# First version of a four-layer residual GNN kernel (mean aggregation, Laplacian ODE step, decay-ranked aggregation, Poincaré layer) with hand-placed semaphores on all five engines

A Trainium2 kernel in raw Bass, reviewed for correctness before it was run.

## The reference

~~~python
import numpy as np
import jax
import jax.numpy as jnp
def _softmax(x, axis=-1):
    return jax.nn.softmax(x, axis=axis)
def _gelu(x):
    return jax.nn.gelu(x, approximate=True)
def _silu(x):
    return jax.nn.silu(x)
def _sigmoid(x):
    return jax.nn.sigmoid(x)
def _layernorm(x, axis=-1, eps=1e-05):
    m = jnp.mean(x, axis=axis, keepdims=True)
    v = jnp.var(x, axis=axis, keepdims=True)
    return (x - m) / jnp.sqrt(v + eps)
def _scatter_add(tgt, idx, src, axis=0):
    return tgt.at[idx].add(src)
def _segment_sum(src, seg, n):
    return jax.ops.segment_sum(src, seg, n)
kernel_name = 'mk_adj_resnorm_d4_adj_r2_917f06'
def setup_inputs(seed: int=0):
    np.random.seed(seed)
    _w = jnp.asarray
    def _rec_inputs():
        import jax
        import jax.numpy as jnp
        _gk = jax.random.key(seed)
        x = -0.000929 + 1 * jax.random.normal(jax.random.fold_in(_gk, 1), (2048, 64), jnp.float32)
        _a = jax.random.bernoulli(jax.random.fold_in(_gk, 2), 0.000976562, (2048, 2048))
        _a = jnp.logical_or(_a, jnp.swapaxes(_a, -1, -2))
        _a = jnp.logical_or(_a, jnp.eye(2048, dtype=bool))
        _af = _a.astype(jnp.float32)
        adj = _af
        return (x, adj)
    x, adj = _rec_inputs()
    def _L0_gnn_setup():
        import jax, jax.numpy as jnp
        import numpy as np
        N, D_IN, D_OUT = (8192, 64, 64)
        AVG_DEG = 32.0
        L2_EPS = 1e-12
        key = jax.random.key(seed)
        kx, ka, kw, kb = jax.random.split(key, 4)
        X = jax.random.normal(kx, (N, D_IN), dtype=jnp.float32)
        adj = (jax.random.uniform(ka, (N, N)) < AVG_DEG / N).astype(jnp.float32)
        bound = 1.0 / np.sqrt(2 * D_IN)
        W = jax.random.uniform(kw, (2 * D_IN, D_OUT), dtype=jnp.float32, minval=-bound, maxval=bound)
        b = jax.random.uniform(kb, (D_OUT,), dtype=jnp.float32, minval=-bound, maxval=bound)
        return {'X': X, 'adj': adj, 'W': W, 'b': b}
    _L0_gnn_all = _L0_gnn_setup()
    _L0_gnn_in = {k: v for k, v in _L0_gnn_all.items() if k in ('W', 'b')}
    del _L0_gnn_all
    def _L1_gnn_setup():
        import jax, jax.numpy as jnp
        import numpy as np
        N, D, H = (8192, 64, 128)
        GAIN = 0.2
        key = jax.random.key(seed)
        ks = jax.random.split(key, 6)
        X = jax.random.normal(ks[0], (N, D), dtype=jnp.float32)
        t = jax.random.uniform(ks[1], (1,), dtype=jnp.float32)
        Wt = jax.random.uniform(ks[2], (N, N), dtype=jnp.float32)
        B = GAIN * jnp.eye(D, dtype=jnp.float32) + 0.01 * jax.random.normal(ks[3], (D, D), dtype=jnp.float32)
        W1 = jax.random.normal(ks[4], (D + 1, H), dtype=jnp.float32) * (1.0 / np.sqrt(D + 1))
        b1 = jnp.zeros((H,), dtype=jnp.float32)
        W2 = jax.random.normal(ks[5], (H, D), dtype=jnp.float32) * (1.0 / np.sqrt(H))
        b2 = jnp.zeros((D,), dtype=jnp.float32)
        return {'X': X, 't': t, 'Wt': Wt, 'B': B, 'W1': W1, 'b1': b1, 'W2': W2, 'b2': b2}
    _L1_gnn_all = _L1_gnn_setup()
    _L1_gnn_in = {k: v for k, v in _L1_gnn_all.items() if k in ('t', 'B', 'W1', 'b1', 'W2', 'b2')}
    del _L1_gnn_all
    def _L2_gnn_setup():
        import jax, jax.numpy as jnp
        import numpy as np
        N, D_IN, D_OUT = (4096, 64, 64)
        MAX_NEIGH = 100
        DECAY = 0.5
        key = jax.random.key(seed)
        k1, k2, k3, k4 = jax.random.split(key, 4)
        stdv = 1.0 / np.sqrt(D_OUT)
        inputs = {'input': jax.random.normal(k1, (N, D_IN), dtype=jnp.float32), 'adj': jax.random.randint(k2, (N, N), 0, 2).astype(jnp.float32), 'weight': jax.random.uniform(k3, (D_IN, D_OUT), minval=-stdv, maxval=stdv, dtype=jnp.float32), 'bias': jax.random.uniform(k4, (D_OUT,), minval=-stdv, maxval=stdv, dtype=jnp.float32)}
        return inputs
    _L2_gnn_all = _L2_gnn_setup()
    _L2_gnn_in = {k: v for k, v in _L2_gnn_all.items() if k in ('weight', 'bias')}
    del _L2_gnn_all
    def _L3_gnn_setup():
        import jax, jax.numpy as jnp
        import numpy as np
        EPS = 1e-08
        def poincare_expmap(v, c):
            sc = jnp.sqrt(c)
            norm = jnp.linalg.norm(v, axis=-1, keepdims=True)
            norm = jnp.clip(norm, 0.0, 10.0)
            return jnp.tanh(sc * norm) * v / (sc * norm + EPS)
        def poincare_logmap(y, c):
            sc = jnp.sqrt(c)
            norm = jnp.linalg.norm(y, axis=-1, keepdims=True)
            norm = jnp.clip(norm, 0.0, 0.999)
            return jnp.arctanh(sc * norm) * y / (sc * norm + EPS)
        key = jax.random.key(seed)
        k1, k2, k3 = jax.random.split(key, 3)
        N, F, U = (8192, 64, 64)
        x = jax.random.normal(k1, (N, F), dtype=jnp.float32)
        adj = jax.random.uniform(k2, (N, N), dtype=jnp.float32)
        kernel = jax.random.normal(k3, (F, U), dtype=jnp.float32)
        kernel = kernel / (jnp.linalg.norm(kernel, axis=0, keepdims=True) + EPS)
        bias = jnp.zeros((U,), dtype=jnp.float32)
        return {'x': x, 'adj': adj, 'kernel': kernel, 'bias': bias}
    _L3_gnn_all = _L3_gnn_setup()
    _L3_gnn_in = {k: v for k, v in _L3_gnn_all.items() if k in ('kernel', 'bias')}
    del _L3_gnn_all
    return {'x': x, 'adj': adj, 'L0_gnn_W': _L0_gnn_in['W'], 'L0_gnn_b': _L0_gnn_in['b'], 'L1_gnn_t': _L1_gnn_in['t'], 'L1_gnn_B': _L1_gnn_in['B'], 'L1_gnn_W1': _L1_gnn_in['W1'], 'L1_gnn_b1': _L1_gnn_in['b1'], 'L1_gnn_W2': _L1_gnn_in['W2'], 'L1_gnn_b2': _L1_gnn_in['b2'], 'L2_gnn_weight': _L2_gnn_in['weight'], 'L2_gnn_bias': _L2_gnn_in['bias'], 'L3_gnn_kernel': _L3_gnn_in['kernel'], 'L3_gnn_bias': _L3_gnn_in['bias']}
def reference(x, adj, L0_gnn_W, L0_gnn_b, L1_gnn_t, L1_gnn_B, L1_gnn_W1, L1_gnn_b1, L1_gnn_W2, L1_gnn_b2, L2_gnn_weight, L2_gnn_bias, L3_gnn_kernel, L3_gnn_bias):
    import jax
    import jax.numpy as jnp
    def _L0_gnn_ref(X, adj, W, b):
        import jax, jax.numpy as jnp
        import numpy as np
        N, D_IN, D_OUT = (8192, 64, 64)
        AVG_DEG = 32.0
        L2_EPS = 1e-12
        deg = jnp.clip(jnp.sum(adj, axis=1, keepdims=True) + 1.0, 1.0, None)
        h_neigh = (adj @ X + X) / deg
        concat = jnp.concatenate([X, h_neigh], axis=1)
        z = concat @ W + b
        out = jax.nn.relu(z)
        norm = jnp.linalg.norm(out, axis=1, keepdims=True)
        return out / jnp.maximum(norm, L2_EPS)
    def _L1_gnn_ref(X, t, Wt, B, W1, b1, W2, b2):
        import jax, jax.numpy as jnp
        import numpy as np
        N, D, H = (8192, 64, 128)
        GAIN = 0.2
        n = X.shape[0]
        tcol = jnp.broadcast_to(t.reshape(1, 1), (n, 1))
        h = jnp.tanh(jnp.concatenate([X, tcol], axis=1) @ W1 + b1)
        u_intra = h @ W2 + b2
        XB = X @ B.T
        u_comm = Wt @ XB - jnp.sum(Wt, axis=1, keepdims=True) * XB
        return u_intra + u_comm
    def _L2_gnn_ref(input, adj, weight, bias):
        import jax, jax.numpy as jnp
        import numpy as np
        N, D_IN, D_OUT = (4096, 64, 64)
        MAX_NEIGH = 100
        DECAY = 0.5
        support = input @ weight
        mask = (adj != 0).astype(support.dtype)
        rank = jnp.cumsum(mask, axis=1)
        deg = rank[:, -1:]
        k = jnp.minimum(deg, float(MAX_NEIGH))
        pos = rank - (deg - k)
        w = mask * jnp.where(pos > 0, DECAY ** (k - pos), 0.0)
        out = w @ support + bias
        return out
    def _L3_gnn_ref(x, adj, kernel, bias):
        import jax, jax.numpy as jnp
        import numpy as np
        EPS = 1e-08
        def poincare_expmap(v, c):
            sc = jnp.sqrt(c)
            norm = jnp.linalg.norm(v, axis=-1, keepdims=True)
            norm = jnp.clip(norm, 0.0, 10.0)
            return jnp.tanh(sc * norm) * v / (sc * norm + EPS)
        def poincare_logmap(y, c):
            sc = jnp.sqrt(c)
            norm = jnp.linalg.norm(y, axis=-1, keepdims=True)
            norm = jnp.clip(norm, 0.0, 0.999)
            return jnp.arctanh(sc * norm) * y / (sc * norm + EPS)
        c = 1.0
        x_proj = poincare_expmap(x, c)
        support = adj @ x_proj
        out = poincare_logmap(support, c)
        return out @ kernel + bias
    x = _layernorm(x + _L0_gnn_ref(x, adj, L0_gnn_W, L0_gnn_b), axis=-1)
    x = _layernorm(x + _L1_gnn_ref(x, L1_gnn_t, adj, L1_gnn_B, L1_gnn_W1, L1_gnn_b1, L1_gnn_W2, L1_gnn_b2), axis=-1)
    x = _layernorm(x + _L2_gnn_ref(x, adj, L2_gnn_weight, L2_gnn_bias), axis=-1)
    x = _layernorm(x + _L3_gnn_ref(x, adj, L3_gnn_kernel, L3_gnn_bias), axis=-1)
    return x
_drawn_inputs = setup_inputs
def setup_inputs(seed=0):
    import zlib
    import numpy as np
    out = dict(_drawn_inputs(seed))
    spreads = {'L1_gnn_b1': (0.0, 0.1), 'L1_gnn_b2': (0.0, 0.1), 'L3_gnn_bias': (0.0, 0.1)}
    factors = {}
    for name, (base, spread) in spreads.items():
        noise = np.random.default_rng([zlib.crc32(name.encode()), seed]).standard_normal(out[name].shape)
        drawn = base * np.exp(spread * noise) if base else spread * noise
        out[name] = jnp.asarray(drawn.astype(out[name].dtype))
    for name, factor in factors.items():
        out[name] = (out[name] * factor).astype(out[name].dtype)
    return out
~~~

## The kernel

A first version; none has passed the check yet.

The kernel keeps the whole 2048×2048 adjacency on chip as transposed bf16 and runs four graph layers over it, each followed by a residual and a layer norm. Node features are split into fp16 high and low parts so that neighbour sums run at 16-bit matmul speed with nearly fp32 accuracy. The decay weights of the third layer are built as bf16 bit patterns by a running PSUM count of later neighbours. PE, ACT, DVE, Pool and SP work on chunks of 512 rows, with one semaphore per handover, so that neighbouring chunks and layers overlap.

~~~python
from contextlib import ExitStack
import numpy as np
import concourse.bass as bass
from concourse import mybir
ALU = mybir.AluOpType
ACT = mybir.ActivationFunctionType
AX_X = mybir.AxisListType.X
F32 = mybir.dt.float32
F16 = mybir.dt.float16
BF16 = mybir.dt.bfloat16
I32 = mybir.dt.int32
I16 = mybir.dt.int16
RMAX = bass.bass_isa.ReduceOp.max
P = 128
QD = 32
NQ = P // QD
CW = 512
NEIGHBOURS = 100
LN_EPS = 1e-5
WCOLS = {"WA": 64, "WB": 64, "W1": 128, "W2": 64, "BT": 64, "WL2": 64, "KI": 128,
         "b0": 64, "b1": 64, "b2": 64, "b3": 64, "w1t": 1, "h_bias": 1, "t": 1}
CCOLS = {"ident": P, "own": P, "past": P, "quads": P, "block": P, "ones": 1}
def column_ranges(widths):
    at, out = 0, {}
    for name, w in widths.items():
        out[name] = (at, at + w)
        at += w
    return out, at
def gnn_kernel(nc, x, adj, wpack, cpack, out):
    N, D = x.shape
    NB = N // P
    NE = N // CW
    NR = NB // NE
    QROWS = N // NQ
    PIECES = NE * NQ
    SLOTS = 4
    H = WCOLS["W1"]
    WR, WTOT = column_ranges(WCOLS)
    CR, CTOT = column_ranges(CCOLS)
    STEP = float(P)
    PART_SCALE = [None, 4096.0, 4096.0, 16384.0]
    SUM_SCALE = [None, 1 / 4096.0, 2.0 ** (127 - NEIGHBOURS) / 4096.0, 1 / 16384.0]
    with ExitStack() as ctx:
        def sb(name, shape, dt):
            return ctx.enter_context(nc.sbuf_tensor(name, shape, dt))
        def psum(name, shape, dt):
            return ctx.enter_context(nc.psum_tensor(name, shape, dt))
        def sem(name):
            return ctx.enter_context(nc.semaphore(name))
        stage = sb("stage", [P, SLOTS, NR, QROWS], F32)
        AT = sb("AT", [P, NB, NE, CW], BF16)
        WT = sb("WT", [P, NB, NE, CW], I16)
        XP = sb("XP", [P, 2, NB, 2 * D], F16)
        X = sb("X", [P, NB, D], F32)
        XB = sb("XB", [P, NR, D], F32)
        weights = sb("weights", [P, WTOT], F32)
        cb = sb("cb", [P, CTOT], BF16)
        diag = sb("diag", [P, NB, P], F16)
        sumA = sb("sumA", [P, 2, NR, P], BF16)
        sumB = sb("sumB", [P, 2, NR // 2, P], BF16)
        later = sb("later", [P, NE, CW], BF16)
        sumC = sb("sumC", [P, P], BF16)
        total = sb("total", [P, NE, NR, NQ, QD], BF16)
        sum_sb = sb("sum_sb", [P, 2, CW], F32)
        xt_sb = sb("xt_sb", [P, 2, CW], F32)
        hid = sb("hid", [P, 2, CW], F32)
        consts = hid[:].rearrange("p a n -> p (a n)")[:, 0:CTOT]
        t = sb("t", [P, NR, D], F32)
        u = sb("u", [P, NR, D], F32)
        sm = sb("sm", [P, 24, NR], F32)
        rdeg = sb("rdeg", [P, NB], F32)
        ndeg = sb("ndeg", [P, NB], F32)
        xs = sb("xs", [P, 8], F32)
        psS = [psum(f"psS{i}", [P, CW], F32) for i in range(2)]
        psC = [psum(f"psC{i}", [P, CW], F32) for i in range(2)]
        psN = [psum(f"psN{i}", [P, CW], F32) for i in range(2)]
        psX = psum("psX", [P, CW], F32)
        psH = psum("psH", [P, CW], F32)
        x_loaded = sem("x_loaded")
        consts_loaded = sem("consts_loaded")
        weights_loaded = sem("weights_loaded")
        filled = [sem(f"filled{i}") for i in range(SLOTS)]
        transposed = sem("transposed")
        cb_ready = sem("cb_ready")
        h_bias_ready = sem("h_bias_ready")
        xmax_ready = sem("xmax_ready")
        xmax_all = sem("xmax_all")
        scale_ready = sem("scale_ready")
        pool_step = sem("pool_step")
        sums_ready = sem("sums_ready")
        parts_ready = sem("parts_ready")
        deg_ready = sem("deg_ready")
        deg_taken = sem("deg_taken")
        diag_ready = sem("diag_ready")
        chain_ready = sem("chain_ready")
        chain_taken = sem("chain_taken")
        sum_ready = sem("sum_ready")
        sum_taken = sem("sum_taken")
        xt_ready = sem("xt_ready")
        xt_taken = sem("xt_taken")
        hid_ready = sem("hid_ready")
        hid_taken = sem("hid_taken")
        dense_ready = sem("dense_ready")
        dense_taken = sem("dense_taken")
        square_ready = sem("square_ready")
        x_ready = sem("x_ready")
        xb_ready = sem("xb_ready")
        dve_step = sem("dve_step")
        norm_ready = sem("norm_ready")
        tanh_ready = sem("tanh_ready")
        atanh_in = sem("atanh_in")
        ln_ready = sem("ln_ready")
        stored = sem("stored")
        def W(name):
            return weights[:, WR[name][0]:WR[name][1]]
        def C(name):
            return cb[:, CR[name][0]:CR[name][1]]
        def layer_chunk(l, e):
            return NE * l + e
        def parts_count(l, e):
            return 1 if l == 0 else 2 + layer_chunk(l - 1, e)
        def over_rows(row):
            if row.shape[1] == NR:
                return row.unsqueeze(2).to_broadcast([P, NR, D])
            return row.unsqueeze(1).to_broadcast([P, NR, D])
        def by_block(chunk):
            return chunk.rearrange("p (Q r b) -> p r Q b", Q=NQ, r=NR)
        CHAIN = NB // 2
        def chain_block(bank, k):
            return (NB - 1 if bank == 0 else CHAIN - 1) - k
        block = ctx.enter_context(nc.Block())
        @block.sync
        def _(sp):
            xd = x.rearrange("(q c b) f -> q b c f", q=NQ, b=QD)
            for q in range(NQ):
                sp.dma_start(X[QD * q:QD * (q + 1)], xd[q]).then_inc(x_loaded, 16)
            sp.dma_start(consts, cpack).then_inc(consts_loaded, 16)
            ad = adj.rearrange("(Q e r b) (q j) -> e Q q b r j", Q=NQ, e=NE, r=NR, q=NQ)
            for m in range(PIECES):
                if m >= SLOTS:
                    sp.wait_ge(transposed, m - SLOTS + 1)
                for q in range(NQ):
                    sp.dma_start(stage[QD * q:QD * (q + 1), m % SLOTS], ad[m // NQ, m % NQ, q]
                                 ).then_inc(filled[m % SLOTS], 16)
                if m == 1:
                    sp.dma_start(weights[:], wpack).then_inc(weights_loaded, 16)
            od = out.rearrange("(q c b) f -> q b c f", q=NQ, b=QD)
            for e in range(NE):
                sp.wait_ge(x_ready, layer_chunk(3, e) + 1)
                for q in range(NQ):
                    sp.dma_start(od[q][:, NR * e:NR * (e + 1)],
                                 X[QD * q:QD * (q + 1), NR * e:NR * (e + 1)]).then_inc(stored, 16)
            sp.wait_ge(stored, 16 * NE * NQ)
        @block.gpsimd
        def _(pool):
            steps = [0]
            def step(ins):
                steps[0] += 1
                ins.then_inc(pool_step, 1)
                pool.wait_ge(pool_step, steps[0])
            pool.wait_ge(xmax_ready, 1)
            nc.gpsimd.partition_all_reduce(xs[:, 1:2], xs[:, 0:1], P, RMAX).then_inc(xmax_all, 1)
            def piece_sums(m):
                e, Q = m // NQ, m % NQ
                cols = slice(P * Q, P * (Q + 1))
                at = AT[:, :, e, cols].rearrange("p (h c) n -> p h c n", h=2)
                pool.wait_ge(transposed, m + 1)
                half = NR
                step(nc.gpsimd.tensor_tensor(sumA[:], at[:, :, 0:half], at[:, :, half:2 * half], ALU.add))
                step(nc.gpsimd.tensor_tensor(sumB[:], sumA[:, :, 0:2], sumA[:, :, 2:4], ALU.add))
                step(nc.gpsimd.tensor_tensor(sumC[:], sumB[:, 0, 0], sumB[:, 0, 1], ALU.add))
                step(nc.gpsimd.tensor_tensor(later[:, e, cols], sumB[:, 1, 0], sumB[:, 1, 1], ALU.add))
                nc.gpsimd.tensor_tensor(total[:, e, :, Q], sumC[:].rearrange("p (r b) -> p r b", r=NR),
                                        later[:, e, cols].rearrange("p (r b) -> p r b", r=NR),
                                        ALU.add).then_inc(sums_ready, 1)
            def diagonals(e):
                pool.wait_ge(deg_taken, e + 1)
                for r in range(NR):
                    c = NR * e + r
                    last = nc.gpsimd.tensor_scalar(diag[:, c], C("ident"),
                                                   ndeg[:, c:c + 1], None, ALU.mult)
                last.then_inc(diag_ready, 1)
            def residual(l, e):
                pool.wait_ge(x_ready, layer_chunk(l - 1, e) + 1)
                if layer_chunk(l, e) > NE:
                    pool.wait_ge(dense_taken, layer_chunk(l, e))
                if l == 1 and e == 0:
                    pool.wait_ge(weights_loaded, 16)
                nc.gpsimd.tensor_tensor(XB[:], X[:, NR * e:NR * (e + 1)], over_rows(W(f"b{l}")),
                                        ALU.add).then_inc(xb_ready, 1)
            for e in range(NE):
                for Q in range(NQ):
                    piece_sums(NQ * e + Q)
                if e >= 1:
                    diagonals(e - 1)
            diagonals(NE - 1)
            for l in range(1, 4):
                for e in range(NE):
                    residual(l, e)
        @block.scalar
        def _(act):
            def take_sum(l, e):
                i = layer_chunk(l, e)
                act.wait_ge(sum_ready, i + 1)
                if i >= 2:
                    act.wait_ge(dense_ready, i - 1)
                if l == 0 and e == 0:
                    act.wait_ge(scale_ready, 1)
                scale = xs[:, 3:4] if l == 0 else SUM_SCALE[l]
                nc.scalar.activation(sum_sb[:, i % 2].rearrange("p (r Q b) -> p r Q b", r=NR, Q=NQ),
                                     by_block(psS[i % 2][:]), ACT.Copy, scale=scale).then_inc(sum_taken, 1)
            def take_xt(l, e):
                j = layer_chunk(l, e)
                act.wait_ge(xt_ready, j + 1)
                if l == 0 and e >= 2:
                    act.wait_ge(dense_ready, j - 1)
                if l == 1:
                    if e < 2:
                        act.wait_ge(dense_ready, j - 1)
                    else:
                        act.wait_ge(hid_ready, e - 1)
                scale = xs[:, 3:4] if l == 0 else SUM_SCALE[1]
                nc.scalar.activation(xt_sb[:, j % 2], psX[:], ACT.Copy, scale=scale).then_inc(xt_taken, 1)
            def take_chain(n):
                act.wait_ge(chain_ready, n + 1)
                e, k, bank = n // NB, n % NB // 2, n % 2
                nc.scalar.activation(WT[:, chain_block(bank, k), e], psC[bank][:], ACT.Relu
                                     ).then_inc(chain_taken, 1)
            def take_hidden(e):
                act.wait_ge(hid_ready, e + 1)
                if e == 0:
                    act.wait_ge(h_bias_ready, 1)
                if e >= 2:
                    act.wait_ge(dense_ready, layer_chunk(1, e - 2) + 1)
                nc.scalar.activation(hid[:, e % 2], psH[:], ACT.Tanh, bias=W("h_bias")).then_inc(hid_taken, 1)
            def norm_tanh(e):
                act.wait_ge(norm_ready, e + 1)
                nc.scalar.activation(sm[:, 9], sm[:, 8], ACT.Tanh).then_inc(tanh_ready, 1)
            def squares_and_logs(e):
                i = layer_chunk(3, e)
                act.wait_ge(dense_ready, i + 1)
                if e >= 1:
                    act.wait_ge(atanh_in, e)
                y = psN[i % 2][:].rearrange("p (r f) -> p r f", r=NR)[:, :, D:2 * D]
                nc.scalar.activation(u[:], y, ACT.Square).then_inc(square_ready, 1)
                act.wait_ge(atanh_in, e + 1)
                nc.scalar.activation(sm[:, 12:14], sm[:, 10:12], ACT.Ln).then_inc(ln_ready, 1)
            for e in range(NE):
                take_sum(0, e)
                take_xt(0, e)
                for n in range(NB * e, NB * (e + 1)):
                    take_chain(n)
            take_xt(1, 0)
            take_xt(1, 1)
            take_hidden(0)
            take_sum(1, 0)
            take_sum(1, 1)
            take_hidden(1)
            take_xt(1, 2)
            take_sum(1, 2)
            take_hidden(2)
            take_xt(1, 3)
            take_sum(1, 3)
            take_hidden(3)
            for e in range(2):
                take_sum(2, e)
            norm_tanh(0)
            take_sum(2, 2)
            norm_tanh(1)
            take_sum(2, 3)
            norm_tanh(2)
            norm_tanh(3)
            for e in range(NE):
                take_sum(3, e)
                if e >= 1:
                    squares_and_logs(e - 1)
            squares_and_logs(NE - 1)
        @block.vector
        def _(dve):
            steps = [0]
            def step(ins):
                steps[0] += 1
                ins.then_inc(dve_step, 1)
                dve.wait_ge(dve_step, steps[0])
            def transposes(m):
                e, Q = m // NQ, m % NQ
                dve.wait_ge(filled[m % SLOTS], 16 * NQ * (m // SLOTS + 1))
                src = stage[:, m % SLOTS].rearrange("p r j -> p (r j)").bitcast(BF16)[:, 1::2]
                nc.vector.transpose(
                    AT[:, :, e, P * Q:P * (Q + 1)].rearrange("p c (r b) -> p r c b", r=NR),
                    src.rearrange("p (r c a) -> p r c a", r=NR, a=QD)).then_inc(transposed, 1)
            def rsqrt(to, v, s):
                step(nc.vector.tensor_scalar(sm[:, s].bitcast(I32), v.bitcast(I32), 1, None,
                                             ALU.logical_shift_right))
                step(nc.vector.tensor_scalar(to.bitcast(I32), sm[:, s].bitcast(I32), -1.0, 1597463007.0,
                                             ALU.mult, ALU.add))
                for _ in range(3):
                    step(nc.vector.tensor_tensor(sm[:, s], to, to, ALU.mult))
                    step(nc.vector.scalar_tensor_tensor(sm[:, s], sm[:, s], -0.5, v, ALU.mult, ALU.mult))
                    step(nc.vector.scalar_tensor_tensor(to, sm[:, s], 1.5, to, ALU.add, ALU.mult))
            def layer_norm(l, e):
                Xe = X[:, NR * e:NR * (e + 1)]
                step(nc.vector.tensor_reduce(sm[:, 0], t[:], AX_X, ALU.add))
                step(nc.vector.scalar_tensor_tensor(t[:], over_rows(sm[:, 0]), -1.0 / D, t[:],
                                                    ALU.mult, ALU.add))
                step(nc.vector.tensor_tensor(u[:], t[:], t[:], ALU.mult))
                step(nc.vector.tensor_reduce(sm[:, 2], u[:], AX_X, ALU.add))
                step(nc.vector.tensor_scalar(sm[:, 3], sm[:, 2], 1.0 / D, LN_EPS, ALU.mult, ALU.add))
                rsqrt(sm[:, 4], sm[:, 3], 5)
                nc.vector.tensor_tensor(Xe, t[:], over_rows(sm[:, 4]), ALU.mult).then_inc(x_ready, 1)
                dve.wait_ge(x_ready, layer_chunk(l, e) + 1)
            def split(l, e, rows, scale):
                parts = XP[:, l % 2, NR * e:NR * (e + 1)]
                step(nc.vector.tensor_scalar(parts[:, :, 0:D], rows, scale, None, ALU.mult))
                nc.vector.scalar_tensor_tensor(parts[:, :, D:2 * D], rows, scale, parts[:, :, 0:D],
                                               ALU.mult, ALU.subtract).then_inc(parts_ready, 1)
            def take_degrees(e):
                dve.wait_ge(deg_ready, e + 1)
                cs = slice(NR * e, NR * (e + 1))
                step(nc.vector.tensor_scalar(rdeg[:, cs], psH[:, cs], 1.0, 1.0, ALU.add, ALU.max))
                step(nc.vector.reciprocal(rdeg[:, cs], rdeg[:, cs]))
                nc.vector.tensor_scalar(ndeg[:, cs], psH[:, cs], -1.0, None, ALU.mult).then_inc(deg_taken, 1)
            def finish0(e):
                z = psN[e % 2][:].rearrange("p (k r f) -> p k r f", k=2, r=NR)
                Xe = X[:, NR * e:NR * (e + 1)]
                dve.wait_ge(dense_ready, e + 1)
                step(nc.vector.tensor_tensor(t[:], z[:, 1], over_rows(rdeg[:, NR * e:NR * (e + 1)]), ALU.mult))
                nc.vector.tensor_tensor(t[:], t[:], z[:, 0], ALU.add).then_inc(dense_taken, 1)
                dve.wait_ge(dense_taken, e + 1)
                step(nc.vector.tensor_tensor(t[:], t[:], over_rows(W("b0")), ALU.add))
                step(nc.vector.scalar_tensor_tensor(u[:], t[:], 0.0, t[:], ALU.max, ALU.mult))
                step(nc.vector.tensor_reduce(sm[:, 0], u[:], AX_X, ALU.add))
                step(nc.vector.tensor_scalar(sm[:, 1], sm[:, 0], 1e-24, None, ALU.max))
                rsqrt(sm[:, 2], sm[:, 1], 5)
                step(nc.vector.scalar_tensor_tensor(t[:], t[:], 0.0, over_rows(sm[:, 2]), ALU.max, ALU.mult))
                step(nc.vector.tensor_tensor(t[:], t[:], Xe, ALU.add))
                layer_norm(0, e)
                split(1, e, Xe, PART_SCALE[1])
            def finish(l, e):
                i = layer_chunk(l, e)
                y = psN[i % 2][:].rearrange("p (r f) -> p r f", r=NR)[:, :, 0:D] if l == 3 else \
                    psN[i % 2][:, 0:NR * D].rearrange("p (r f) -> p r f", r=NR)
                Xe = X[:, NR * e:NR * (e + 1)]
                dve.wait_ge(dense_ready, i + 1)
                dve.wait_ge(xb_ready, i - NE + 1)
                if l == 3:
                    log_map(e)
                    step(nc.vector.tensor_tensor(t[:], y, over_rows(sm[:, 15]), ALU.mult))
                    nc.vector.tensor_tensor(t[:], t[:], XB[:], ALU.add).then_inc(dense_taken, 1)
                else:
                    nc.vector.tensor_tensor(t[:], y, XB[:], ALU.add).then_inc(dense_taken, 1)
                dve.wait_ge(dense_taken, i + 1)
                layer_norm(l, e)
                if l == 1:
                    split(2, e, Xe, PART_SCALE[2])
                if l == 2:
                    exp_map(e)
                    split(3, e, u[:], PART_SCALE[3])
            def norm_of(to, n2, s):
                step(nc.vector.tensor_scalar(sm[:, s + 1], n2, 1e-30, None, ALU.max))
                rsqrt(to, sm[:, s + 1], s)
                step(nc.vector.tensor_tensor(to, to, n2, ALU.mult))
            def exp_map(e):
                step(nc.vector.tensor_tensor(sm[:, 6], sm[:, 4], sm[:, 4], ALU.mult))
                step(nc.vector.tensor_tensor(sm[:, 6], sm[:, 6], sm[:, 2], ALU.mult))
                norm_of(sm[:, 7], sm[:, 6], 16)
                nc.vector.tensor_scalar(sm[:, 8], sm[:, 7], 10.0, None, ALU.min).then_inc(norm_ready, 1)
                dve.wait_ge(norm_ready, e + 1)
                step(nc.vector.tensor_scalar(sm[:, 7], sm[:, 8], 1e-8, None, ALU.add))
                step(nc.vector.reciprocal(sm[:, 7], sm[:, 7]))
                dve.wait_ge(tanh_ready, e + 1)
                step(nc.vector.tensor_tensor(sm[:, 7], sm[:, 7], sm[:, 9], ALU.mult))
                step(nc.vector.tensor_tensor(u[:], X[:, NR * e:NR * (e + 1)], over_rows(sm[:, 7]), ALU.mult))
            def log_map(e):
                n, n2, small = sm[:, 7], sm[:, 6], sm[:, 14]
                dve.wait_ge(square_ready, e + 1)
                step(nc.vector.tensor_reduce(n2, u[:], AX_X, ALU.add))
                norm_of(n, n2, 16)
                step(nc.vector.tensor_scalar(n, n, 0.999, None, ALU.min))
                step(nc.vector.tensor_scalar(sm[:, 10], n, 1.0, None, ALU.add))
                nc.vector.tensor_scalar(sm[:, 11], n, -1.0, 1.0, ALU.mult, ALU.add).then_inc(atanh_in, 1)
                dve.wait_ge(atanh_in, e + 1)
                step(nc.vector.tensor_tensor(n2, n, n, ALU.mult))
                step(nc.vector.tensor_scalar(small, n2, 1.0 / 13, 1.0 / 11, ALU.mult, ALU.add))
                for odd in (9, 7, 5, 3, 1):
                    step(nc.vector.tensor_tensor(small, small, n2, ALU.mult))
                    step(nc.vector.tensor_scalar(small, small, 1.0 / odd, None, ALU.add))
                step(nc.vector.tensor_tensor(small, small, n, ALU.mult))
                step(nc.vector.tensor_scalar(sm[:, 18], n, 0.25, None, ALU.is_ge))
                step(nc.vector.tensor_scalar(n, n, 1e-8, None, ALU.add))
                step(nc.vector.reciprocal(n, n))
                dve.wait_ge(ln_ready, e + 1)
                step(nc.vector.tensor_tensor(sm[:, 15], sm[:, 12], sm[:, 13], ALU.subtract))
                step(nc.vector.scalar_tensor_tensor(sm[:, 15], sm[:, 15], 0.5, small, ALU.mult, ALU.subtract))
                step(nc.vector.tensor_tensor(sm[:, 15], sm[:, 15], sm[:, 18], ALU.mult))
                step(nc.vector.tensor_tensor(sm[:, 15], sm[:, 15], small, ALU.add))
                step(nc.vector.tensor_tensor(sm[:, 15], sm[:, 15], n, ALU.mult))
            dve.wait_ge(x_loaded, 16 * NQ)
            nc.vector.tensor_reduce(xs[:, 0:1], X[:].rearrange("p c f -> p (c f)"), AX_X, ALU.max,
                                    apply_absolute_value=True).then_inc(xmax_ready, 1)
            dve.wait_ge(consts_loaded, 16)
            nc.vector.tensor_copy(cb[:], consts).then_inc(cb_ready, 1)
            transposes(0)
            dve.wait_ge(xmax_all, 1)
            step(nc.vector.tensor_scalar(xs[:, 2:3].bitcast(I32), xs[:, 1:2].bitcast(I32), 0x7F800000, None,
                                         ALU.bitwise_and))
            step(nc.vector.tensor_scalar(xs[:, 2:3], xs[:, 2:3], 2.0 ** -100, 2.0 ** 100, ALU.max, ALU.min))
            nc.vector.tensor_scalar(xs[:, 3:4], xs[:, 2:3], 2.0 ** -14, None, ALU.mult).then_inc(scale_ready, 1)
            dve.wait_ge(scale_ready, 1)
            step(nc.vector.reciprocal(xs[:, 4:5], xs[:, 3:4]))
            step(nc.vector.tensor_scalar(XP[:, 0, :, 0:D], X[:], xs[:, 4:5], None, ALU.mult))
            nc.vector.scalar_tensor_tensor(XP[:, 0, :, D:2 * D], X[:], xs[:, 4:5], XP[:, 0, :, 0:D],
                                           ALU.mult, ALU.subtract).then_inc(parts_ready, 1)
            transposes(1)
            dve.wait_ge(weights_loaded, 16)
            nc.vector.scalar_tensor_tensor(W("h_bias"), W("w1t"), W("t"), W("h_bias"), ALU.mult, ALU.add
                                           ).then_inc(h_bias_ready, 1)
            for m in range(2, PIECES):
                transposes(m)
                if m >= NQ and m % NQ == 1:
                    take_degrees(m // NQ - 1)
                    finish0(m // NQ - 1)
            take_degrees(NE - 1)
            finish0(NE - 1)
            for l in range(1, 4):
                for e in range(NE):
                    finish(l, e)
        @block.tensor
        def _(pe):
            def sums(l, e, groups):
                i = layer_chunk(l, e)
                for g in groups:
                    if g == 0 and i >= 2:
                        pe.wait_ge(sum_taken, i - 1)
                    pe.wait_ge(parts_ready, parts_count(l, g))
                    if l == 2:
                        pe.wait_ge(chain_taken, NB * NE)
                    for c in range(NR * g, NR * (g + 1)):
                        matrix = WT[:, c, e].bitcast(BF16) if l == 2 else AT[:, c, e]
                        last = c == NB - 1 and l >= 2
                        ins = nc.tensor.matmul(psS[i % 2][:], XP[:, l % 2, c], matrix, start=(c == 0), stop=last)
                        if last:
                            ins.then_inc(sum_ready, 1)
            def add_own(l, e):
                i = layer_chunk(l, e)
                if l == 1:
                    pe.wait_ge(diag_ready, e + 1)
                view = by_block(psS[i % 2][:])
                for r in range(NR):
                    c = NR * e + r
                    ins = nc.tensor.matmul(view[:, r], XP[:, l % 2, c], diag[:, c] if l == 1 else C("ident"),
                                           start=False, stop=(r == NR - 1))
                ins.then_inc(sum_ready, 1)
            def transpose_x(l, e):
                j = layer_chunk(l, e)
                if j >= 1:
                    pe.wait_ge(xt_taken, j)
                pe.wait_ge(parts_ready, parts_count(l, e))
                for r in range(NR):
                    ins = nc.tensor.matmul(psX[:, P * r:P * (r + 1)], XP[:, l % 2, NR * e + r], C("ident"),
                                           start=True, stop=True)
                ins.then_inc(xt_ready, 1)
            def degrees(e):
                if e >= 1:
                    pe.wait_ge(deg_taken, e)
                for r in range(NR):
                    c = NR * e + r
                    ins = nc.tensor.matmul(psH[:, c:c + 1],
                                           total[:, e, r].rearrange("p Q b -> p (Q b)"), C("ones"), start=True, stop=True)
                ins.then_inc(deg_ready, 1)
            def chain(n):
                e, k, bank = n // NB, n % NB // 2, n % 2
                acc, c = psC[bank][:], chain_block(bank, k)
                if n >= 2:
                    pe.wait_ge(chain_taken, n - 1)
                if k == 0:
                    nc.tensor.matmul(acc, C("quads"), total[:, e].rearrange("p r Q b -> p Q r b"), start=True, stop=False)
                    if bank == 1:
                        nc.tensor.matmul(acc, C("block"), later[:, e], start=False, stop=False)
                else:
                    nc.tensor.matmul(acc, C("past"), AT[:, c + 1, e], start=False, stop=False,
                                     skip_group_check=True)
                nc.tensor.matmul(acc, C("own"), AT[:, c, e], start=False, stop=True,
                                 skip_group_check=(k > 0)).then_inc(chain_ready, 1)
            def hidden(e):
                pe.wait_ge(xt_taken, layer_chunk(1, e) + 1)
                pe.wait_ge(hid_taken, e) if e else pe.wait_ge(deg_taken, NE)
                nc.tensor.matmul(psH[:], W("W1"), xt_sb[:, (NE + e) % 2], start=True, stop=True
                                 ).then_inc(hid_ready, 1)
            def dense(l, e):
                i = layer_chunk(l, e)
                pe.wait_ge(sum_taken, i + 1)
                if i >= 2:
                    pe.wait_ge(dense_taken, i - 1)
                if l == 0:
                    pe.wait_ge(xt_taken, e + 1)
                    pe.wait_ge(weights_loaded, 16)
                if l == 1:
                    pe.wait_ge(hid_taken, e + 1)
                for r in range(NR):
                    cols = slice(P * r, P * (r + 1))
                    own = sum_sb[:, i % 2, cols]
                    if l == 0:
                        nc.tensor.matmul(psN[i % 2][:, D * r:D * (r + 1)], xt_sb[:, e % 2, cols], W("WA"),
                                         start=True, stop=True)
                        ins = nc.tensor.matmul(psN[i % 2][:, D * (NR + r):D * (NR + r + 1)], own, W("WB"),
                                               start=True, stop=True)
                    if l == 1:
                        to = psN[i % 2][:, D * r:D * (r + 1)]
                        nc.tensor.matmul(to, hid[:, e % 2, cols], W("W2"), start=True, stop=False)
                        ins = nc.tensor.matmul(to, own, W("BT"), start=False, stop=True)
                    if l == 2:
                        ins = nc.tensor.matmul(psN[i % 2][:, D * r:D * (r + 1)], own, W("WL2"),
                                               start=True, stop=True)
                    if l == 3:
                        ins = nc.tensor.matmul(psN[i % 2][:, 2 * D * r:2 * D * (r + 1)], own, W("KI"),
                                               start=True, stop=True)
                ins.then_inc(dense_ready, 1)
            every = range(NE)
            pe.wait_ge(cb_ready, 1)
            for e in range(NE):
                pe.wait_ge(transposed, NQ * (e + 1))
                sums(0, e, every)
                add_own(0, e)
                transpose_x(0, e)
                pe.wait_ge(sums_ready, NQ * (e + 1))
                degrees(e)
                for n in range(NB * e, NB * (e + 1)):
                    chain(n)
                    if n % NB == 1:
                        dense(0, e)
            sums(1, 0, every[:-1])
            transpose_x(1, 0)
            sums(1, 1, every[:-1])
            transpose_x(1, 1)
            hidden(0)
            sums(1, 0, every[-1:])
            add_own(1, 0)
            sums(1, 1, every[-1:])
            add_own(1, 1)
            hidden(1)
            dense(1, 0)
            transpose_x(1, 2)
            sums(1, 2, every)
            add_own(1, 2)
            dense(1, 1)
            hidden(2)
            transpose_x(1, 3)
            sums(1, 3, every)
            add_own(1, 3)
            dense(1, 2)
            hidden(3)
            for l in (2, 3):
                sums(l, 0, every[:1])
                dense(l - 1, 3)
                sums(l, 0, every[1:-1])
                sums(l, 1, every[:-1])
                sums(l, 0, every[-1:])
                sums(l, 1, every[-1:])
                dense(l, 0)
                sums(l, 2, every)
                dense(l, 1)
                sums(l, 3, every)
                dense(l, 2)
            dense(3, 3)
def packed_weights(inputs):
    def twice(w):
        return np.concatenate([w, w], axis=0)
    def on_all(v):
        return np.broadcast_to(v.reshape(1, -1), (P, v.size))
    w0, w1, k = inputs["L0_gnn_W"], inputs["L1_gnn_W1"], inputs["L3_gnn_kernel"]
    d = k.shape[0]
    cols = {
        "WA": twice(w0[:d]), "WB": twice(w0[d:]), "W1": twice(w1[:d]), "W2": inputs["L1_gnn_W2"],
        "BT": twice(inputs["L1_gnn_B"].T), "WL2": twice(inputs["L2_gnn_weight"]),
        "KI": twice(np.concatenate([k, np.eye(d, dtype=k.dtype)], axis=1)),
        "b0": on_all(inputs["L0_gnn_b"]), "b1": on_all(inputs["L1_gnn_b2"]),
        "b2": on_all(inputs["L2_gnn_bias"]), "b3": on_all(inputs["L3_gnn_bias"]),
        "w1t": w1[d].reshape(-1, 1), "h_bias": inputs["L1_gnn_b1"].reshape(-1, 1), "t": on_all(inputs["L1_gnn_t"]),
    }
    return np.ascontiguousarray(np.concatenate([cols[n] for n in WCOLS], axis=1))
def packed_constants():
    j1, j = np.meshgrid(np.arange(P), np.arange(P), indexing="ij")
    same = j1 // QD == j // QD
    step, top = float(P), float(P * NEIGHBOURS)
    own = top * (j1 == j) - step * (same & (j1 > j))
    block = -step * same
    quads = -step * (j1 // QD > j // QD)
    cols = {"ident": np.eye(P), "own": own, "past": block - own, "quads": quads, "block": block,
            "ones": np.ones((P, 1))}
    return np.concatenate([cols[n] for n in CCOLS], axis=1).astype(np.float32)
def kernel(**inputs):
    import concourse.bacc as bacc
    from concourse.bass_utils import run_bass_kernel_spmd
    inputs = {name: np.asarray(a) for name, a in inputs.items()}
    nc = bacc.Bacc("TRN2", target_bir_lowering=False, num_devices=1)
    arrays = {
        "x": np.ascontiguousarray(inputs["x"]), "adj": np.ascontiguousarray(inputs["adj"]),
        "weights_packed": packed_weights(inputs), "constants_packed": packed_constants(),
    }
    args = [nc.dram_tensor(name, a.shape, mybir.dt.from_np(a.dtype), kind="ExternalInput").ap()
            for name, a in arrays.items()]
    out = nc.dram_tensor("out", arrays["x"].shape, F32, kind="ExternalOutput").ap()
    gnn_kernel(nc, *args, out)
    result = run_bass_kernel_spmd(nc, [arrays], core_ids=[0])
    return result.results[0]["out"]
~~~

## The check

The check is the build for the chip, then a run in the instruction-level simulator with its race detector on. The run must end, and the outputs must be finite and agree with the reference within bounds. The ways it can end:

A. it passes
B. a data race: two accesses to the same memory (SBUF, PSUM or DRAM) that nothing orders, a PSUM bank conflict among them
C. a semaphore race: a wait that different increments can meet, or an increment or clear that is not ordered with a wait and can change what the wait sees
D. deadlock or hang: instructions wait on each other for ever, whether the build finds the cycle, the simulator stops, or the run times out
E. NaN or inf turns up in an output or on the way
F. wrong values: finite, but they differ from the reference by more than the check allows
G. a read of memory that was never written or still holds another tile's data, or an access out of bounds
H. the build refuses the kernel: no space, an operand or instruction that the hardware rules do not allow, or a check of the builder such as low-precision accumulation
I. the chip stops the program with an error

## The review, before the run

Sizes: NB=16, NE=4, NR=4, PIECES=16.

**Space.** The SBUF tensors add up to about 212,270 bytes per partition. The Trainium skill's SBUF page gives about 208 KiB usable, so they fit with a few hundred bytes left. The eight `[P, 512]` fp32 PSUM tensors take exactly eight banks.

**Layouts.** `AT[32q+a, c, e, 128Q+32r+b]` matches the node order of `X`. `by_block` and the `add_own` views agree with it. `sumC` covers chunks 0–7 and `later` covers 8–15, which is what bank 1 of the chain needs.

**Chain numerics.** 12800 and 12928 are exact in bf16. `128*(100-later)` in int16 is the bf16 pattern of 2^(-27-later), and `SUM_SCALE[2]` undoes this. fp16 parts stay within 2^15. Three Newton steps suffice in `rsqrt`.

**Stage slots.** `sp.wait_ge(transposed, m - SLOTS + 1)` guards reuse. `filled` reaches 64 per round, and the next round starts only after the transpose. Safe.

**`consts` inside `hid`.** The DVE copy to `cb` precedes `cb_ready`, then PE, then `hid_ready`, then ACT. Safe.

**PSUM.**
- `psS`: `sum_taken >= i-1` before reuse.
- `psC`: `chain_taken >= n-1`.
- `psX`: `xt_taken >= j`.
- `psH`: `deg_taken`, then `hid_taken`.
- `psN`: `dense_taken >= i-1`. ACT's `Square` read is covered through `square_ready` and DVE.

**`XP` slots.** `split(2, ·)` follows `dense(1,0)`, after all layer 0 reads. `split(3, ·)` follows `dense(2,0)`, after all layer 1 reads. `parts_ready` ends at 1+4+4+4=13, equal to `parts_count(3,3)`.

**`XB`.** Pool waits for `dense_taken` before rewriting; DVE waits for `xb_ready` before reading `XB` and before overwriting `X`. Safe.

**Deadlock.** The PE, ACT, DVE and Pool orders were followed through all layers, including `norm_tanh` between `take_sum(2, ·)` calls and `squares_and_logs` between `take_sum(3, ·)` calls. Every wait is met by work that does not depend on it. Each counting semaphore has one producer.

**`u` in layer 3: the least trusted place.** ACT writes it with `nc.scalar.activation(u[:], y, ACT.Square)`. DVE reduces it in `log_map(e)`. DVE then uses the same buffer as scratch in `layer_norm(3, e)`: `tensor_tensor(u[:], t[:], t[:], ALU.mult)`, then a reduce of `u`.

ACT's guard for the next chunk is `act.wait_ge(atanh_in, e)`. `log_map(e-1)` raises that count after its own reduce of `u`, but before `layer_norm(3, e-1)` has begun. The guard therefore covers only the first of the two DVE uses.

The other ACT wait does not close the gap. For e=1, `Square` needs `dense_ready >= 14`, from `dense(3,1)`. With i=13, that matmul waits for `sum_taken >= 14` and `dense_taken >= 12`, where 12 is `finish(2,3)`. In general `dense(3,e)` reaches back only to `dense_taken` of `finish(3,e-2)`. The intervening `take_sum(3, e+1)` waits only on `sum_ready` and an earlier `dense_ready`.

So `Square` of chunk 1 and both `u` accesses in `layer_norm(3,0)` are unordered. The same holds for chunks 2 and 3. The overlap is also likely in time. After `atanh_in`, DVE still has some twenty-five short steps before it touches `u`, while PE needs only `sums(3,2)` and `dense(3,1)`. If `Square` lands first, `log_map(1)` reduces chunk 0's squares. If it lands between the multiply and the reduce, the variance is wrong.

The first chunk is safe. `dense(3,0)` needs `parts_ready >= 13`, so DVE has finished with `u` in layer 2.

**Build risks.** Three forms depend on the builder: fp16 stationary with bf16 moving operands, strided `add_own` outputs, and the strided bf16 `transpose`. None breaks a rule stated in the material at hand.

Chances: A 6%, B 75%, C 2%, D 2%, E 1%, F 3%, G 2%, H 8%, I 1%.

Forecast: B

## The result

The version failed with a data race.

~~~text
RaceCondition: Single-core race (core 0)
WRITE(u) without proper synchronization with prior op WRITE(u) which is Activation instruction #98, but this WRITE is only synchronized with Activation instructions through #96.
Prior Instruction I-596 : ACT Activation wait:S[atanh_in]>=1 out=[dt.float32@u_set:[[256, 128], [1, 256]]] in=[dt.float32@psN1_set+64:[[512, 128], [128, 4], [1, 64]], 0, 1, 0] func=ActivationFunctionType.Square  update:S[square_ready]++1
Current Instruction I-1572 : DVE TensorTensor wait:S[dve_step]>=404 out=[dt.float32@u_set:[[256, 128], [1, 256]]] in=[dt.float32@t_set:[[256, 128], [1, 256]], dt.float32@t_set:[[256, 128], [1, 256]]] op=AluOpType.mult  update:S[dve_step]++1
~~~

## The repair

A later version passed the same check. Against the failing version:

~~~diff
--- before.py
+++ after.py
@@ -67,6 +67,7 @@
         consts = hid[:].rearrange("p a n -> p (a n)")[:, 0:CTOT]
         t = sb("t", [P, NR, D], F32)
         u = sb("u", [P, NR, D], F32)
+        sq = xt_sb[:, 0, 0:NR * D].rearrange("p (r f) -> p r f", r=NR)
         sm = sb("sm", [P, 24, NR], F32)
         rdeg = sb("rdeg", [P, NB], F32)
         ndeg = sb("ndeg", [P, NB], F32)
@@ -242,7 +243,7 @@
                 if e >= 1:
                     act.wait_ge(atanh_in, e)
                 y = psN[i % 2][:].rearrange("p (r f) -> p r f", r=NR)[:, :, D:2 * D]
-                nc.scalar.activation(u[:], y, ACT.Square).then_inc(square_ready, 1)
+                nc.scalar.activation(sq, y, ACT.Square).then_inc(square_ready, 1)
                 act.wait_ge(atanh_in, e + 1)
                 nc.scalar.activation(sm[:, 12:14], sm[:, 10:12], ACT.Ln).then_inc(ln_ready, 1)
             for e in range(NE):
@@ -374,7 +375,7 @@
             def log_map(e):
                 n, n2, small = sm[:, 7], sm[:, 6], sm[:, 14]
                 dve.wait_ge(square_ready, e + 1)
-                step(nc.vector.tensor_reduce(n2, u[:], AX_X, ALU.add))
+                step(nc.vector.tensor_reduce(n2, sq, AX_X, ALU.add))
                 norm_of(n, n2, 16)
                 step(nc.vector.tensor_scalar(n, n, 0.999, None, ALU.min))
                 step(nc.vector.tensor_scalar(sm[:, 10], n, 1.0, None, ALU.add))
~~~

## Which parts matter

Each of these was run through the same check:

- only the part of the repair at lines 70 to 70 (from `sm = sb("sm", [P, 24, NR], F32)`) of the failing version: failed with a data race, as before
- the repair without its part at lines 245 to 245 (from `nc.scalar.activation(u[:], y, ACT.Square).then_inc(square_ready, 1)`) of the failing version: produced NaN or inf ("NonfiniteError: dt.float32@sm_set+40:[[96, 128], [1, 8]]_acted has 272 nan elements, 26.5625%")
- the repair without its part at lines 377 to 377 (from `step(nc.vector.tensor_reduce(n2, u[:], AX_X, ALU.add))`) of the failing version: produced NaN or inf ("NonfiniteError: dt.float32@sm_set+40:[[96, 128], [1, 8]]_acted has 245 nan elements, 23.92578125%")

## Why

**The fault.** In layer 3 the buffer `u` has two owners. ACT fills it with squares: `nc.scalar.activation(u[:], y, ACT.Square).then_inc(square_ready, 1)`. DVE sums them in `log_map(e)`, then uses `u` again as scratch in `layer_norm(3, e)`: `step(nc.vector.tensor_tensor(u[:], t[:], t[:], ALU.mult))`, followed by a reduce of `u`.

Before the next chunk's square, ACT waits with `act.wait_ge(atanh_in, e)`. DVE raises that semaphore in the middle of `log_map`, after its reduce of `u` but before the layer norm of the same chunk. The guard covers DVE's first use of `u` and not the second.

**Which trip.** The message can be counted out.
- ACT issues 18 activations per chunk in the first loop (72), 12 in layer 1 (84) and 8 in layer 2 (92). Layer 3 then runs `take_sum(3, 0)` as 93, `take_sum(3, 1)` as 94, Square of chunk 0 as 95, Ln of chunk 0 as 96, `take_sum(3, 2)` as 97 and Square of chunk 1 as 98. So #98 is Square for e=1. Its `S[atanh_in]>=1` and `psN1` (i=13) agree.
- DVE steps: 4 in the prologue, 37 per chunk of layer 0, 17 per chunk of layer 1 and 36 per chunk of layer 2, which is 364. `log_map(0)` adds 37 and the product with `y` adds 1. The first two steps of `layer_norm(3, 0)` bring the total to 404. The next step is the write of `u`, so the reported instruction belongs to chunk 0.

DVE's latest knowledge of ACT at that point is `dve.wait_ge(ln_ready, e + 1)`, which is Ln of chunk 0. That is the "through #96" in the message.

PE does not close the gap. `dense(3, 1)` waits for `dense_taken` to reach 12, which ends with `finish(2, 3)`. Nothing makes Square of chunk 1 wait for `layer_norm(3, 0)`.

In the order reported, Square of chunk 1 comes first and DVE overwrites it with chunk 0's `t*t`. `log_map(1)` would then pass its wait on `square_ready` and sum the wrong chunk.

**The repair.** ACT now writes `sq`, a 256-column view of `xt_sb` slot 0, and DVE's first reduce reads `sq`. `u` becomes private to DVE, so its in-order steps suffice. `sq` has one DVE reader, and `atanh_in` rises after that read, so the existing guard is now the right one.

The alias is safe. The last earlier reader of slot 0 is `hidden(2)`, and ACT waited for it in `take_hidden(2)`. This cures the fault; it does not merely silence the checker.

**The parts.** The definition of `sq` alone leaves the race. The two uses must change together:
- With ACT still writing `u`, DVE sums stale transposed features.
- With DVE still reading `u`, it sums, in chunk 0, the signed output of `exp_map`.

Either sum can be negative. `norm_of` multiplies it by the reciprocal root of the clamped value, so `n` becomes hugely negative, 1+n is negative, and Ln gives NaN. The counts, 272 and 245 of 1024, fit about half of the 512 values of 1+n.

**Not settled.** The message names one pair, so the same gap for chunks 2 and 3 is read from the code. No run shows how wrong the output would have been. Waiting instead on `x_ready` of the previous chunk before Square should also order the two, at the price of overlap (not run).

## On a chip

It could do harm on a chip: ACT and DVE could overwrite each other's values in `u`, giving a wrong norm for one chunk or a wrong variance for another, and nothing in the kernel would report it. This rests on the code and on the Trainium skill's "Trainium Architecture — The Big Picture", which says that engines run independently and that unsynchronised access to the same memory is a real hazard; no chip run is shown.

## The review in hindsight

The review named the cause, the buffer and the letter. The deciding step was to ask what the guard's increment had come after: "`log_map(e-1)` raises that count after its own reduce of `u`, but before `layer_norm(3, e-1)` has begun."

It then looked for another path that might order the two. It put numbers on `dense(3,1)` and found that `dense_taken` reaches back only to 12, which closed that escape. Its estimate of "some twenty-five short steps" between `atanh_in` and DVE's next touch of `u` agrees with the code.

Its build doubts (mixed fp16 and bf16 operands, strided `add_own` outputs, the strided transpose) proved harmless in this check: the repaired version keeps all three and passes.

## What to carry to other kernels

When a scratch buffer is shared between two engines, list every use of it in the consumer up to the producer's next write, including uses inside helper functions. The semaphore that frees the buffer must be raised after the last use, not after the first read. If an early release is wanted for overlap, give the handed-over data a buffer that the consumer does not also use as scratch, change the writer and the reader together, and check every other use of the memory that the new buffer occupies.
